# Re-timing the FFN schedule: router, deferred attention tail, D-term, h2 and gelu/up events

A Trainium2 kernel in raw Bass, reviewed for correctness before it was run.

## The reference

~~~python
import numpy as np
import jax
import jax.numpy as jnp
def _softmax(x, axis=-1):
    return jax.nn.softmax(x, axis=axis)
def _gelu(x):
    return jax.nn.gelu(x, approximate=True)
def _silu(x):
    return jax.nn.silu(x)
def _sigmoid(x):
    return jax.nn.sigmoid(x)
def _layernorm(x, axis=-1, eps=1e-05):
    m = jnp.mean(x, axis=axis, keepdims=True)
    v = jnp.var(x, axis=axis, keepdims=True)
    return (x - m) / jnp.sqrt(v + eps)
def _scatter_add(tgt, idx, src, axis=0):
    return tgt.at[idx].add(src)
def _segment_sum(src, seg, n):
    return jax.ops.segment_sum(src, seg, n)
kernel_name = 'mk_adaln_d1_jaxref_r8_e7967e'
def setup_inputs(seed: int=0):
    np.random.seed(seed)
    _w = jnp.asarray
    def _L0_attn_setup():
        import jax, jax.numpy as jnp
        import numpy as np
        key = jax.random.key(seed)
        ks = jax.random.split(key, 5)
        B, S, D = (1, 512, 256)
        H, Dh = (16, 128)
        scale = 1.0 / np.sqrt(D).astype(np.float32)
        return {'x': jax.random.normal(ks[0], (B, S, D), dtype=jnp.float32), 'W_K': jax.random.normal(ks[1], (H, Dh, D), dtype=jnp.float32) * scale, 'W_Q': jax.random.normal(ks[2], (H, Dh, D), dtype=jnp.float32) * scale, 'W_V': jax.random.normal(ks[3], (H, Dh, D), dtype=jnp.float32) * scale, 'W_O': jax.random.normal(ks[4], (D, H * Dh), dtype=jnp.float32) * scale}
    _L0_attn_in = _L0_attn_setup()
    def _L0_ffn_setup():
        import jax, jax.numpy as jnp
        import numpy as np
        COST_LAMBDA = 1e-07
        HID = [128, 256, 384, 512, 128, 256, 384, 512]
        TOP_K = 2
        def _gelu(v):
            return jax.nn.gelu(v, approximate=False)
        def _forward(x, down_w, down_b, up_w, up_b, router_w, router_b, shared_w1, shared_b1, shared_w2, shared_b2, core_w, core_b, expert_params):
            E = len(expert_params)
            h = x @ down_w + down_b
            cost = jnp.array([w1.shape[0] * w1.shape[1] + w2.shape[0] * w2.shape[1] for w1, _, w2, _ in expert_params], jnp.float32)
            logits = x @ router_w + router_b - COST_LAMBDA * cost
            probs = jax.nn.softmax(logits, axis=-1)
            topv, topi = jax.lax.top_k(probs, TOP_K)
            gate = jax.nn.softmax(topv, axis=-1)
            out = jnp.zeros_like(h)
            for k in range(TOP_K):
                mask = jax.nn.one_hot(topi[..., k], E, dtype=h.dtype)
                acc = jnp.zeros_like(h)
                for e, (w1, b1, w2, b2) in enumerate(expert_params):
                    hm = h * mask[..., e:e + 1]
                    acc = acc + (_gelu(_gelu(hm) @ w1 + b1) @ w2 + b2)
                out = out + acc * gate[..., k:k + 1]
            out = out + 0.1 * (_gelu(_gelu(h) @ shared_w1 + shared_b1) @ shared_w2 + shared_b2)
            out = out @ up_w + up_b
            out = out + (_gelu(x) @ core_w + core_b)
            return out
        key = jax.random.key(seed)
        ks = iter(jax.random.split(key, 80))
        def W(shape):
            return jax.random.normal(next(ks), shape, jnp.float32) * 0.02
        B, T, D, L = (4, 256, 256, 128)
        inp = {'x': jax.random.normal(next(ks), (B, T, D), jnp.float32)}
        inp['down_w'] = W((D, L))
        inp['down_b'] = jnp.zeros((L,), jnp.float32)
        inp['up_w'] = W((L, D))
        inp['up_b'] = jnp.zeros((D,), jnp.float32)
        inp['router_w'] = W((D, len(HID)))
        inp['router_b'] = jnp.zeros((len(HID),), jnp.float32)
        inp['shared_w1'] = W((L, L))
        inp['shared_b1'] = jnp.zeros((L,), jnp.float32)
        inp['shared_w2'] = W((L, L))
        inp['shared_b2'] = jnp.zeros((L,), jnp.float32)
        inp['core_w'] = W((D, D))
        inp['core_b'] = jnp.zeros((D,), jnp.float32)
        for e, h in enumerate(HID):
            inp[f'e{e}_w1'] = W((L, h))
            inp[f'e{e}_b1'] = jnp.zeros((h,), jnp.float32)
            inp[f'e{e}_w2'] = W((h, L))
            inp[f'e{e}_b2'] = jnp.zeros((L,), jnp.float32)
        return inp
    _L0_ffn_in = _L0_ffn_setup()
    _L0_c = _w((lambda *s: np.random.randn(*s).astype(np.float32) * 0.05)(4, 256))
    _L0_wmod = _w((lambda *s: np.random.randn(*s).astype(np.float32) * 0.05)(256, 6 * 256) * 256 ** (-0.5))
    _d = {'L0_attn_x': _L0_attn_in['x'], 'L0_attn_W_K': _L0_attn_in['W_K'], 'L0_attn_W_Q': _L0_attn_in['W_Q'], 'L0_attn_W_V': _L0_attn_in['W_V'], 'L0_attn_W_O': _L0_attn_in['W_O'], 'L0_ffn_down_w': _L0_ffn_in['down_w'], 'L0_ffn_down_b': _L0_ffn_in['down_b'], 'L0_ffn_up_w': _L0_ffn_in['up_w'], 'L0_ffn_up_b': _L0_ffn_in['up_b'], 'L0_ffn_router_w': _L0_ffn_in['router_w'], 'L0_ffn_router_b': _L0_ffn_in['router_b'], 'L0_ffn_shared_w1': _L0_ffn_in['shared_w1'], 'L0_ffn_shared_b1': _L0_ffn_in['shared_b1'], 'L0_ffn_shared_w2': _L0_ffn_in['shared_w2'], 'L0_ffn_shared_b2': _L0_ffn_in['shared_b2'], 'L0_ffn_core_w': _L0_ffn_in['core_w'], 'L0_ffn_core_b': _L0_ffn_in['core_b'], 'L0_ffn_e0_w1': _L0_ffn_in['e0_w1'], 'L0_ffn_e0_b1': _L0_ffn_in['e0_b1'], 'L0_ffn_e0_w2': _L0_ffn_in['e0_w2'], 'L0_ffn_e0_b2': _L0_ffn_in['e0_b2'], 'L0_ffn_e1_w1': _L0_ffn_in['e1_w1'], 'L0_ffn_e1_b1': _L0_ffn_in['e1_b1'], 'L0_ffn_e1_w2': _L0_ffn_in['e1_w2'], 'L0_ffn_e1_b2': _L0_ffn_in['e1_b2'], 'L0_ffn_e2_w1': _L0_ffn_in['e2_w1'], 'L0_ffn_e2_b1': _L0_ffn_in['e2_b1'], 'L0_ffn_e2_w2': _L0_ffn_in['e2_w2'], 'L0_ffn_e2_b2': _L0_ffn_in['e2_b2'], 'L0_ffn_e3_w1': _L0_ffn_in['e3_w1'], 'L0_ffn_e3_b1': _L0_ffn_in['e3_b1'], 'L0_ffn_e3_w2': _L0_ffn_in['e3_w2'], 'L0_ffn_e3_b2': _L0_ffn_in['e3_b2'], 'L0_ffn_e4_w1': _L0_ffn_in['e4_w1'], 'L0_ffn_e4_b1': _L0_ffn_in['e4_b1'], 'L0_ffn_e4_w2': _L0_ffn_in['e4_w2'], 'L0_ffn_e4_b2': _L0_ffn_in['e4_b2'], 'L0_ffn_e5_w1': _L0_ffn_in['e5_w1'], 'L0_ffn_e5_b1': _L0_ffn_in['e5_b1'], 'L0_ffn_e5_w2': _L0_ffn_in['e5_w2'], 'L0_ffn_e5_b2': _L0_ffn_in['e5_b2'], 'L0_ffn_e6_w1': _L0_ffn_in['e6_w1'], 'L0_ffn_e6_b1': _L0_ffn_in['e6_b1'], 'L0_ffn_e6_w2': _L0_ffn_in['e6_w2'], 'L0_ffn_e6_b2': _L0_ffn_in['e6_b2'], 'L0_ffn_e7_w1': _L0_ffn_in['e7_w1'], 'L0_ffn_e7_b1': _L0_ffn_in['e7_b1'], 'L0_ffn_e7_w2': _L0_ffn_in['e7_w2'], 'L0_ffn_e7_b2': _L0_ffn_in['e7_b2'], 'L0_c': _L0_c, 'L0_wmod': _L0_wmod}
    _x0 = _d['L0_attn_x']
    _d['L0_attn_x'] = jax.random.normal(jax.random.fold_in(jax.random.key(seed), 1), (4, 512, 256), dtype=_x0.dtype)
    del _x0
    return _d
def reference(L0_attn_x, L0_attn_W_K, L0_attn_W_Q, L0_attn_W_V, L0_attn_W_O, L0_ffn_down_w, L0_ffn_down_b, L0_ffn_up_w, L0_ffn_up_b, L0_ffn_router_w, L0_ffn_router_b, L0_ffn_shared_w1, L0_ffn_shared_b1, L0_ffn_shared_w2, L0_ffn_shared_b2, L0_ffn_core_w, L0_ffn_core_b, L0_ffn_e0_w1, L0_ffn_e0_b1, L0_ffn_e0_w2, L0_ffn_e0_b2, L0_ffn_e1_w1, L0_ffn_e1_b1, L0_ffn_e1_w2, L0_ffn_e1_b2, L0_ffn_e2_w1, L0_ffn_e2_b1, L0_ffn_e2_w2, L0_ffn_e2_b2, L0_ffn_e3_w1, L0_ffn_e3_b1, L0_ffn_e3_w2, L0_ffn_e3_b2, L0_ffn_e4_w1, L0_ffn_e4_b1, L0_ffn_e4_w2, L0_ffn_e4_b2, L0_ffn_e5_w1, L0_ffn_e5_b1, L0_ffn_e5_w2, L0_ffn_e5_b2, L0_ffn_e6_w1, L0_ffn_e6_b1, L0_ffn_e6_w2, L0_ffn_e6_b2, L0_ffn_e7_w1, L0_ffn_e7_b1, L0_ffn_e7_w2, L0_ffn_e7_b2, L0_c, L0_wmod):
    def _L0_attn_ref(x, W_K, W_Q, W_V, W_O):
        import jax, jax.numpy as jnp
        import numpy as np
        b, pos, d_model = x.shape
        d_head = W_K.shape[1]
        k = jnp.einsum('ihd,bpd->biph', W_K, x)
        q = jnp.einsum('ihd,bpd->biph', W_Q, x)
        v = jnp.einsum('ihd,bpd->biph', W_V, x)
        scores = jnp.einsum('biph,biqh->biqp', k, q)
        mask = jnp.tril(jnp.ones((pos, pos), dtype=x.dtype))
        masked = scores * mask - jnp.float32(10000000000.0) * (1.0 - mask)
        attn = jax.nn.softmax(masked / jnp.sqrt(jnp.float32(d_head)), axis=-1)
        z = jnp.einsum('biqp,biph->biqh', attn, v)
        z_flat = jnp.transpose(z, (0, 2, 1, 3)).reshape(b, pos, -1)
        out = jnp.einsum('df,bqf->bqd', W_O, z_flat)
        return out
    def _L0_ffn_ref(x, down_w, down_b, up_w, up_b, router_w, router_b, shared_w1, shared_b1, shared_w2, shared_b2, core_w, core_b, e0_w1, e0_b1, e0_w2, e0_b2, e1_w1, e1_b1, e1_w2, e1_b2, e2_w1, e2_b1, e2_w2, e2_b2, e3_w1, e3_b1, e3_w2, e3_b2, e4_w1, e4_b1, e4_w2, e4_b2, e5_w1, e5_b1, e5_w2, e5_b2, e6_w1, e6_b1, e6_w2, e6_b2, e7_w1, e7_b1, e7_w2, e7_b2):
        import jax, jax.numpy as jnp
        import numpy as np
        COST_LAMBDA = 1e-07
        HID = [128, 256, 384, 512, 128, 256, 384, 512]
        TOP_K = 2
        def _gelu(v):
            return jax.nn.gelu(v, approximate=False)
        def _forward(x, down_w, down_b, up_w, up_b, router_w, router_b, shared_w1, shared_b1, shared_w2, shared_b2, core_w, core_b, expert_params):
            E = len(expert_params)
            h = x @ down_w + down_b
            cost = jnp.array([w1.shape[0] * w1.shape[1] + w2.shape[0] * w2.shape[1] for w1, _, w2, _ in expert_params], jnp.float32)
            logits = x @ router_w + router_b - COST_LAMBDA * cost
            probs = jax.nn.softmax(logits, axis=-1)
            topv, topi = jax.lax.top_k(probs, TOP_K)
            gate = jax.nn.softmax(topv, axis=-1)
            out = jnp.zeros_like(h)
            for k in range(TOP_K):
                mask = jax.nn.one_hot(topi[..., k], E, dtype=h.dtype)
                acc = jnp.zeros_like(h)
                for e, (w1, b1, w2, b2) in enumerate(expert_params):
                    hm = h * mask[..., e:e + 1]
                    acc = acc + (_gelu(_gelu(hm) @ w1 + b1) @ w2 + b2)
                out = out + acc * gate[..., k:k + 1]
            out = out + 0.1 * (_gelu(_gelu(h) @ shared_w1 + shared_b1) @ shared_w2 + shared_b2)
            out = out @ up_w + up_b
            out = out + (_gelu(x) @ core_w + core_b)
            return out
        ep = [(e0_w1, e0_b1, e0_w2, e0_b2), (e1_w1, e1_b1, e1_w2, e1_b2), (e2_w1, e2_b1, e2_w2, e2_b2), (e3_w1, e3_b1, e3_w2, e3_b2), (e4_w1, e4_b1, e4_w2, e4_b2), (e5_w1, e5_b1, e5_w2, e5_b2), (e6_w1, e6_b1, e6_w2, e6_b2), (e7_w1, e7_b1, e7_w2, e7_b2)]
        return _forward(x, down_w, down_b, up_w, up_b, router_w, router_b, shared_w1, shared_b1, shared_w2, shared_b2, core_w, core_b, ep)
    x = L0_attn_x
    mod = (_silu(L0_c) @ L0_wmod).reshape(L0_c.shape[0], 6, 1, -1)
    sa, ca, ga, sb, cb, gb = (mod[:, 0], mod[:, 1], mod[:, 2], mod[:, 3], mod[:, 4], mod[:, 5])
    ga = (2 * (ga >= 0) - 1) * jnp.maximum(jnp.abs(ga), 0.25)
    gb = (2 * (gb >= 0) - 1) * jnp.maximum(jnp.abs(gb), 0.25)
    h = _layernorm(x, axis=-1) * (1 + ca) + sa
    x = x + ga * _L0_attn_ref(h, L0_attn_W_K, L0_attn_W_Q, L0_attn_W_V, L0_attn_W_O)
    h = _layernorm(x, axis=-1) * (1 + cb) + sb
    x = x + gb * _L0_ffn_ref(h, L0_ffn_down_w, L0_ffn_down_b, L0_ffn_up_w, L0_ffn_up_b, L0_ffn_router_w, L0_ffn_router_b, L0_ffn_shared_w1, L0_ffn_shared_b1, L0_ffn_shared_w2, L0_ffn_shared_b2, L0_ffn_core_w, L0_ffn_core_b, L0_ffn_e0_w1, L0_ffn_e0_b1, L0_ffn_e0_w2, L0_ffn_e0_b2, L0_ffn_e1_w1, L0_ffn_e1_b1, L0_ffn_e1_w2, L0_ffn_e1_b2, L0_ffn_e2_w1, L0_ffn_e2_b1, L0_ffn_e2_w2, L0_ffn_e2_b2, L0_ffn_e3_w1, L0_ffn_e3_b1, L0_ffn_e3_w2, L0_ffn_e3_b2, L0_ffn_e4_w1, L0_ffn_e4_b1, L0_ffn_e4_w2, L0_ffn_e4_b2, L0_ffn_e5_w1, L0_ffn_e5_b1, L0_ffn_e5_w2, L0_ffn_e5_b2, L0_ffn_e6_w1, L0_ffn_e6_b1, L0_ffn_e6_w2, L0_ffn_e6_b2, L0_ffn_e7_w1, L0_ffn_e7_b1, L0_ffn_e7_w2, L0_ffn_e7_b2)
    return x
_drawn_inputs = setup_inputs
def setup_inputs(seed=0):
    import zlib
    import numpy as np
    out = dict(_drawn_inputs(seed))
    spreads = {'L0_ffn_down_b': (0.0, 0.8),
     'L0_ffn_up_b': (0.0, 0.337),
     'L0_ffn_router_b': (0.0, 0.8),
     'L0_ffn_shared_b1': (0.0, 0.8),
     'L0_ffn_shared_b2': (0.0, 0.8),
     'L0_ffn_core_b': (0.0, 0.311),
     'L0_ffn_e0_b1': (0.0, 0.8),
     'L0_ffn_e0_b2': (0.0, 0.8),
     'L0_ffn_e1_b1': (0.0, 0.8),
     'L0_ffn_e1_b2': (0.0, 0.8),
     'L0_ffn_e2_b1': (0.0, 0.8),
     'L0_ffn_e2_b2': (0.0, 0.8),
     'L0_ffn_e3_b1': (0.0, 0.8),
     'L0_ffn_e3_b2': (0.0, 0.8),
     'L0_ffn_e4_b1': (0.0, 0.8),
     'L0_ffn_e4_b2': (0.0, 0.8),
     'L0_ffn_e5_b1': (0.0, 0.8),
     'L0_ffn_e5_b2': (0.0, 0.8),
     'L0_ffn_e6_b1': (0.0, 0.8),
     'L0_ffn_e6_b2': (0.0, 0.8),
     'L0_ffn_e7_b1': (0.0, 0.8),
     'L0_ffn_e7_b2': (0.0, 0.8)}
    factors = {'L0_ffn_down_w': 8.0,
     'L0_ffn_up_w': 3.494,
     'L0_ffn_router_w': 8.0,
     'L0_ffn_shared_w1': 8.0,
     'L0_ffn_shared_w2': 8.0,
     'L0_ffn_e0_w1': 8.0,
     'L0_ffn_e0_w2': 8.0,
     'L0_ffn_e1_w1': 8.0,
     'L0_ffn_e1_w2': 8.0,
     'L0_ffn_e2_w1': 8.0,
     'L0_ffn_e2_w2': 8.0,
     'L0_ffn_e3_w1': 8.0,
     'L0_ffn_e3_w2': 8.0,
     'L0_ffn_e4_w1': 8.0,
     'L0_ffn_e4_w2': 8.0,
     'L0_ffn_e5_w1': 8.0,
     'L0_ffn_e5_w2': 8.0,
     'L0_ffn_e6_w1': 8.0,
     'L0_ffn_e6_w2': 8.0,
     'L0_ffn_e7_w1': 8.0,
     'L0_ffn_e7_w2': 8.0}
    for name, (base, spread) in spreads.items():
        noise = np.random.default_rng([zlib.crc32(name.encode()), seed]).standard_normal(out[name].shape)
        drawn = base * np.exp(spread * noise) if base else spread * noise
        out[name] = jnp.asarray(drawn.astype(out[name].dtype))
    for name, factor in factors.items():
        out[name] = (out[name] * factor).astype(out[name].dtype)
    return out
~~~

## The kernel before

This version passed the check below.

Parts that the change does not touch are left out, as marked.

~~~python
from contextlib import ExitStack
import concourse.bass as bass
from concourse import mybir
F32 = mybir.dt.float32
F32R = mybir.dt.float32r
U32 = mybir.dt.uint32
ALU = mybir.AluOpType
ACT = mybir.ActivationFunctionType
AX = mybir.AxisListType
B, S, D, H, DH = 4, 512, 256, 16, 128
NU = B * H
NG = 4
HID = [128, 256, 384, 512, 128, 256, 384, 512]
NC = sum(HID) // 128
ORDER = [3, 2, 0, 1, 4, 5, 6, 7]
PLACE = [n for n, e in enumerate(ORDER) for _ in range(HID[e] // 128)]
LAG = 4
FIRST_ACC = 6
EULER = 2.718281828459045
WARM = 60, 16, 12
INV = 1.0 / float(DH) ** 0.5
BIG = 3.0e38
F_W1, F_DOWN, F_CORE, F_SH1, F_SH2, F_UP, F_RT = 0, 2560, 2816, 3328, 3456, 3584, 3840
F_END = 3856
W2_END = NC * 128
C_ID, C_MASK, C_EXM, C_IOTA, C_COST, C_RB, C_ONE, C_END = 0, 128, 640, 800, 808, 816, 824, 832
B_DOWN, B_SH1, B_B1, B_SH2, B_END = 0, 1, 2, 22, 23
P_OFF = [0, 128, 384, 768]
S_AT = [(1, 0), (2, 256), (1, 128), (0, 0)]
S_ORDER = [(1, [0, 2]), (0, [3]), (2, [1])]
T_BLK = [(0, 4), (4, 3), (8, 2), (7, 1)]
def unit(u):
    return u // 16, (u % 16) // 4, u % 4
def attention_plan():
# ... lines 35 to 39 left out
    for b in (1, 2, 3):
        i = (0, 2, 5)[b - 1]
        if b == 1:
            put(pre, i, ("h", b, 0))
            put(post, i, ("h", b, 1))
            continue
        fill[i] = [[("st", b, 0)], [("st", b, 1)], [("st", b, 2)], [("st", b, 3)]]
        fill[i + 1] = [[("nm", b, 0)], [("nm", b, 1)]]
        put(post, i + 1, ("h", b, 0))
        put(post, i + 2, ("h", b, 1))
    for n in range(4, 16):
        put(pre, 16 * (n // 4 - 1) + 5 + 2 * (n % 4), ("wh", n))
    for n in range(16, 20):
        put(pre, 34 + n, ("wh", n))
    for b in range(2):
        fill[54 + 4 * b] = [[("st", B + b, k)] for k in range(4)]
        fill[55 + 4 * b] = [[("nm", B + b, 0)], [("nm", B + b, 1)]]
        put(post, 55 + 4 * b, ("h2", b, 0))
        put(post, 56 + 4 * b, ("h2", b, 1))
    put(post, 60, ("wh", 20))
    plan = [("mod0",)] + [("st", 0, k) for k in range(4)] + [
        ("silu",), ("nb", 0), ("nm", 0, 0), ("nm", 0, 1), ("mod",), ("wh", 0), ("ld", 2),
        ("h", 0, 0), ("h", 0, 1), ("wh", 1), ("ld", 3),
        ("q", 0), ("st", 1, 0), ("st", 1, 1), ("k", 0), ("wh", 2), ("ld", 4), ("S", 0), ("st", 1, 2), ("st", 1, 3),
        ("q", 1), ("ri", 0), ("k", 1), ("norm", 0), ("nb", 1), ("ty", 0), ("nm", 1, 0), ("nm", 1, 1), ("v", 0, 0),
        ("mg",), ("tr", 0), ("S", 1), ("q", 2), ("ri", 1), ("k", 2), ("norm", 1), ("ty", 1), ("pt", 0), ("mh",), ("v", 0, 1),
        ("wh", 3), ("tr", 1)]
    loads = {0: [5]}
    for i, events in pre.items():
        for ev in events:
            if ev[0] == "wh":
                loads.setdefault(i + 1, []).append(ev[1] + 2)
    for i in range(NU - 3):
        steps = list(fill.get(i, []))
        def add(*events):
            for ev in events:
                plan.append(ev)
                if steps and ev[0] in ("S", "q", "wo", "z", "v"):
                    plan.extend(steps.pop(0))
        add(("S", i + 2), ("q", i + 3), ("ri", i + 2), ("k", i + 3), ("norm", i + 2))
        if i >= 2:
            add(("wo", i // 2 - 1, i % 2))
        add(("ty", i + 2), ("v", i // 2 + 1, i % 2), ("pt", i + 1))
        add(*pre.get(i, []))
        add(("z", i), ("tr", i + 2))
        plan += [("ld", n) for n in loads.get(i, [])]
        plan += [ev for group in steps for ev in group]
        plan += post.get(i, [])
    u = NU - 1
    plan += [("S", u), ("wo", u // 2 - 2, 1), ("v", u // 2, 1), ("ex", u), ("ri", u), ("r", 0), ("rs", 0, 1),
             ("rs", 0, 2), ("pt", u - 1), ("ra",), ("wx", u // 2 - 2, 1), ("b1",)] + [("rs", 0, k) for k in range(3, 10)] + [
             ("dn", 0), ("z", u - 2)]
    return plan + [("norm", u), ("ty", u), ("tr", u), ("z", u - 1), ("ld", 22)]
def ffn_plan():
    last = NU // 2 - 1
    at = {}
    def put(t, j, *events):
        at.setdefault((t, j), []).extend(events)
    def router(b, steps, weights):
        first, exps, rest = steps
        put(*first, ("r", b))
        put(first[0], first[1] + 1, ("rs", b, 1), ("rs", b, 2))
        for c in range(4):
            put(exps[0], exps[1] + c, ("rp", b, c))
        for k, j in enumerate(rest[1], 3):
            put(rest[0], j, ("rs", b, k))
        put(*weights, ("wt", b))
    put(0, 0, ("rs", 0, 10), ("rs", 0, 11), ("rs", 0, 12))
    put(0, 1, ("wo", last - 1, 0), ("rs", 0, 13), ("rs", 0, 14))
    put(0, 2, ("wo", last - 1, 1), ("wh", 21))
    put(0, 3, ("pt", NU - 1), ("wt", 0), ("wl", 0), ("wl", 1), ("wl", 2))
    put(0, 4, ("wh", 22))
    router(1, ((0, 5), (0, 7), (0, (11, 11, 11, 12, 12, 14, 14, 16, 16, 16, 17, 17))), (0, 19))
    put(0, 6, ("z", NU - 1))
    put(0, 7, ("st", 6, 0), ("st", 6, 1))
    put(0, 8, ("wo", last, 0), ("st", 6, 2), ("st", 6, 3))
    put(0, 9, ("wo", last, 1), ("wl", 3), ("nb", 6))
    put(0, 10, ("nm", 6, 0))
    put(0, 11, ("nm", 6, 1), ("d0", 0))
    put(0, 12, ("d0", 1))
    put(0, 13, ("dn", 1))
    put(0, 14, ("h2", 2, 0), ("d0", 2))
    put(0, 15, ("h2", 2, 1), ("st", 7, 0))
    put(0, 16, ("st", 7, 1), ("st", 7, 2))
    put(0, 17, ("st", 7, 3), ("dta", 0))
    put(0, 18, ("nb", 7), ("dta", 1))
    put(0, 19, ("nm", 7, 0), ("dta", 2))
    put(0, 20, ("nm", 7, 1))
    put(1, 0, ("dt",))
    put(1, 3, ("h2", 3, 0))
    put(1, 4, ("h2", 3, 1), ("D", 0))
    put(1, 5, ("hs", 0, 0))
    put(1, 7, ("gx", 0, 0), ("hs", 0, 1))
    put(1, 9, ("gx", 0, 1))
    late = 14, 14, 14, 15, 15, 16, 16, 18, 18, 18, 19, 19
    router(2, ((1, 5), (1, 8), (1, late)), (2, 0))
    router(3, ((2, 4), (2, 5), (2, late)), (3, 0))
    for t in range(1, B):
        first = t == 1
        put(t, 0, ("xb", t - 1))
        put(t, 3, ("D", t))
        put(t, 6, ("o", t - 1))
        put(t, 11 if first else 7, ("up", t - 1, 0))
        put(t, 12 if first else 8, ("up", t - 1, 1))
        put(t, 12 if first else 9, ("hs", t, 0))
        put(t, 14 if first else 11, ("gx", t, 0), ("hs", t, 1))
        put(t, 17 if first else 14, ("gx", t, 1))
        if t + 1 < B:
            put(t, 17, ("dn", t + 1))
    put(B - 1, 16, ("xb", B - 1))
    chunks = B * (NC + 1)
    plan, later = [], []
    for n in range(chunks + LAG + 1):
        m = n - LAG
        if 0 <= m < chunks and EXP_OF(m) != EXP_OF(m + 1) and EXP_OF(m) != (0, 1) or m == FIRST_ACC:
            t, e = EXP_OF(m) if m != FIRST_ACC else (0, 1)
            plan.append(("acc", t, e))
            if e and 8 * t + e + 3 < 8 * B:
                later.append(8 * t + e + 3)
        while later and ("wt", later[0] // 8) in plan and ("wl", 3) in plan:
            plan.append(("wl", later.pop(0)))
        if n < chunks:
            plan.append(("w1", n))
        if LAG <= n < chunks + LAG:
            plan.append(("w2", m))
        plan += at.get(divmod(n, NC + 1), [])
    plan += [("ug", B - 1, 0), ("ug", B - 1, 1), ("o", B - 1), ("up", B - 1, 0), ("up", B - 1, 1)]
    return plan
def EXP_OF(n):
    t, j = divmod(n, NC + 1)
    return t, (0 if j == 0 else 1 + PLACE[j - 1])
MISC = {"h": True, "q": True, "k": True, "v": True, "z": True, "wo": False, "h2": True, "r": False,
        "dn": True, "up": False, "wt": False, "D": False, "mg": False, "ms": False, "dt": False}
BY_V = (0, 1, 21, 22)
ACT_NM = ((0, 1), (1, 0), (1, 1), (6, 0), (6, 1), (7, 0), (7, 1))
NB_AT = {0: 1, 1: 2, 6: 3, 7: 4}
OWN = [("acc", B - 1, 8)]
def build(nc, x, ct, wmod, wat, wfa, wfb, cst, bcol, b2, ub, cb, out, scr, scw):
    attention = attention_plan()
    plan = attention + ffn_plan()
    use, rd, last_of, bank_no, used_before = {}, {}, {}, {}, {}
    for n, ev in enumerate(plan):
        if ev[0] in MISC:
            use[ev] = len(use)
            free = range(5 if n < len(attention) else 2)
            bank_no[ev] = min(free, key=lambda k: use[last_of[k]] if k in last_of else -1)
            used_before[ev] = last_of.get(bank_no[ev])
            last_of[bank_no[ev]] = ev
            if MISC[ev[0]]:
                rd[ev] = len(rd)
# ... lines 190 to 196 left out
    with ExitStack() as ctx:
        def sb(name, cols, dt=F32, parts=128):
            return ctx.enter_context(nc.sbuf_tensor(name, [parts, cols], dt))
        def sem(name):
            return ctx.enter_context(nc.semaphore(name))
        hh, hl = sb("hh", 4096, F32R), sb("hl", 4096, F32R)
        W = [sb("W0", 8192, F32R), sb("W1", 8192, F32R)]
        X = sb("X", 4096)
# ... lines 205 to 216 left out
        sm = sb("sm", 4)
        nb = sb("nb", 4)
        ri = sb("ri", 4)
        wg = sb("wg", 128)
# ... lines 221 to 224 left out
        sb("spare", 8)
        Dz = sb("Dz", 128, mybir.dt.bfloat16)
        Dm = sb("Dm", 128, F32R, parts=96)
        g0z = sb("g0z", 320, F32R)
        with ExitStack() as att:
            def sa(name, cols, dt=F32):
                return att.enter_context(nc.sbuf_tensor(name, [128, cols], dt))
            qk = sa("qk", 2048, F32R)
            PB = sa("PB", 1280)
# ... lines 234 to 246 left out
        PS = [ctx.enter_context(nc.psum_tensor(f"S{n}", [128, 512], F32)) for n in range(3)]
        PT = [ctx.enter_context(nc.psum_tensor(f"T{n}", [128, 512], F32)) for n in range(2)]
        M = [ctx.enter_context(nc.psum_tensor(f"M{n}", [128, 512], F32)) for n in range(3)]
        HID_AT = PS + M[2:]
# ... lines 251 to 290 left out
        def hTc(b, k, c):
            s = slice(b * 1024 + k * 512 + c * 128, b * 1024 + k * 512 + c * 128 + 128)
            return hh[:, s], hl[:, s]
        def wt(slot, at, n):
            return W[slot][:, at:at + n], W[slot][:, 4096 + at:4096 + at + n]
        def z_half(u, c2):
            e = u % 2
            return 2 * e + c2 if u // 2 % 2 == 0 else e + 2 * c2
        def zs(u):
            if u == NU - 2:
                both = ur[:, 1024:2048].rearrange("p (s a n) -> p s a n", s=2, a=2)
                return both[:, :, 0], both[:, :, 1]
# ... lines 303 to 305 left out
        def zc(u, c2, c):
            if u == NU - 2:
                o = 1024 + c2 * 512 + 128 * c
                return ur[:, o:o + 128], ur[:, o + 256:o + 384]
# ... lines 310 to 339 left out
        def xn_at(ev):
            return stage[:, 0:1024] if ev[:2] in (("h2", 2), ("h2", 3)) else tmp[:]
        def lane(pair, a, n):
            return pair[0][:, a:a + n], pair[1][:, a:a + n]
# ... lines 344 to 353 left out
        def piece_after(n):
            if n < 8:
                return None
            if n < 20:
                return ("wo", 8 * (n // 4) - 9, 1)
            return (("q", NU - 1), ("k", NU - 1), ("v", NU // 2 - 1, 1))[n - 20]
        tmp_read = [use[("h", b, 1)] + 1 for b in range(B)] + [use[("h2", b, 1)] + 1 for b in range(B)]
        block = ctx.enter_context(nc.Block())
        @block.sync
        def _(sp):
# ... lines 364 to 377 left out
            for ev in plan:
# ... lines 379 to 382 left out
                elif ev[0] == "ld":
                    n = ev[1]
                    lo_done(sp, n - 2)
                    load(n)
                elif ev[0] == "wt":
                    t = ev[1]
                    sp.wait_ge(me, use[ev] + 1)
                    sp.dma_start(scw[8 * t:8 * t + 8, :], wF(t)).then_inc(s_ws[t], 16)
                elif ev[0] == "wl":
                    i = ev[1]
                    sp.wait_ge(s_ws[i // 8], 16)
                    if i in (0, 3):
                        sp.wait_ge(me, use[("wo", NU // 2 - 5 + 4 * (i == 3), 1)] + 1)
                    elif i < 3:
                        sp.wait_ge(mf, use[("h2", 1, 1)] + 1)
                    else:
                        sp.wait_ge(s_ac, acc_no[divmod(i - 4, 8)[0], (i - 4) % 8 + 1] + 1)
                    row = i // 8 * 8 + ORDER[i % 8]
                    sp.dma_start(wb_at(i), scw[row:row + 1, :].broadcast_to([128, 512])).then_inc(s_wb[i % 4], 16)
                elif ev[0] == "tr":
# ... lines 403 to 406 left out
                    for b in range(4):
                        src = Yt[32 * b:32 * b + 32, :].rearrange("p (c n) -> p c n", c=4)
                        sp.dma_start(ptl[u % 2][:, 320 * b:320 * b + 320].bitcast(F32), src).then_inc(s_pt[u % 2], 16)
                elif ev == ("z", NU - 1):
                    sp.wait_ge(s_gd, 32)
                    sp.wait_ge(s_pt[1], 64 * (NU // 2))
                    flat = scr[1].rearrange("(o b) n -> o (b n)", o=1)
                    sp.dma_start(gab[:, 1024:2048], flat.broadcast_to([128, 1024])).then_inc(s_gb, 16)
                elif ev[0] == "up" and (ev[2] == 1 or ev[1] == B - 1):
                    _, t, c = ev
                    sp.wait_ge(s_fin, 2 * t + c + 1)
# ... lines 418 to 421 left out
        def _(pool):
# ... lines 423 to 431 left out
            for ev in plan:
                if ev[0] == "st" and ev[2] == 3:
                    if ln_no == 0:
                        pool.wait_ge(s_mh, 2)
# ... lines 436 to 463 left out
                if ev[0] == "rp" or ev[0] == "rs" and ev[2] == 9:
# ... lines 465 to 469 left out
                    pool.tensor_tensor(dst, ebase[:, 0:w], src, ALU.pow).then_inc(s_le, 1)
                if ev == ("wh", 1):
                    _, slot, a, w = piece(1)
                    pool.wait_ge(s_st[1], 16)
                    pool.tensor_copy(wt(slot, a, w)[0], stage[:, 1024:2048]).then_inc(s_w1, 1)
                if ev[0] == "wh" and ev[1] not in BY_V:
                    n = ev[1]
                    _, slot, a, w = piece(n)
                    hi, lo = wt(slot, a, w)
                    hi_done(pool, n)
                    pool.tensor_tensor(lo, stage[:, (n % 2) * 1024:(n % 2) * 1024 + w], hi.bitcast(F32),
                                       ALU.subtract).then_inc(s_wl, 1)
                if ev[0] == "wx" or ev[0] == "wo" and ("wx",) + ev[1:] not in plan:
                    _, p, c2 = ev
                    a = unit(2 * p)[1] * 1024 + c2 * 512
                    pool.wait_ge(me, use[("wo", p, c2)] + 1)
                    if p:
                        pool.wait_ge(s_y, 2 * p + c2 - 1)
                    pool.tensor_tensor(X[:, a:a + 512], X[:, a:a + 512], fb[:, c2 * 512:c2 * 512 + 512],
                                       ALU.add).then_inc(s_y, 1)
                if ev[0] == "pt":
                    u = ev[1]
                    for c in range(0 if u == NU - 2 else 2):
                        s = slice(640 * c, 640 * c + 640)
                        pool.wait_ge(s_ph, 2 * u + c + 1)
                        pool.tensor_tensor(ptl[u % 2][:, s], ptl[u % 2][:, s].bitcast(F32),
                                           pth[u % 2][:, s].bitcast(F32), ALU.subtract).then_inc(s_pl, 1)
                if ev[0] == "hs":
                    _, t, k = ev
                    pool.wait_ge(me, use[("h2", t, 1)] + 1)
                    pool.wait_ge(mf, use[("h2", 3, 1)] + 1)
                    a, l = hT(t, k)
                    pool.wait_ge(s_xg, 2 * t + k)
                    pool.tensor_tensor(stage[:, 0:512], a.bitcast(F32), l.bitcast(F32), ALU.add).then_inc(s_hs, 1)
                if ev[0] == "xb":
# ... lines 505 to 514 left out
                    pool.tensor_tensor(y, y, gg.broadcast_to([128, 4, 256]), ALU.add).then_inc(s_xb, 1)
                if ev[0] == "up" and ev[1] < B - 1:
                    _, t, c = ev
                    y = X[:, t * 1024 + c * 512:t * 1024 + c * 512 + 512]
# ... lines 519 to 522 left out
        def _(act):
            act.dma_start(sil[:, 0:8], ct).then_inc(s_ct, 16)
            def exps(u, ns):
                for n in ns:
# ... lines 527 to 530 left out
                    for i in chunks:
                        w = 128 * (i + 1)
                        a = S_AT[i][1]
                        ins = act.activation(PB[:, P_OFF[i]:P_OFF[i] + w], PS[bk][:, a:a + w], ACT.Exp,
                                             bias=nb[:, i:i + 1], scale=-1.0, accum_out=sm[:, i:i + 1])
                    ins.then_inc(s_E, 1)
            for ev in plan:
# ... lines 538 to 541 left out
                elif kind == "b1":
                    act.wait_ge(s_bc, 16)
                    act.activation(g0[:, 0:20], bc[:, B_B1:B_B1 + 20], ACT.Gelu).then_inc(s_g0, 1)
                elif kind == "wh" and ev[1] != 1:
                    n = ev[1]
                    _, slot, a, w = piece(n)
                    act.wait_ge(s_st[n % 2], 16 * (n // 2 + 1))
                    if piece_after(n):
                        act.wait_ge(mf, use[piece_after(n)] + 1)
                    act.copy(wt(slot, a, w)[0], stage[:, (n % 2) * 1024:(n % 2) * 1024 + w]).then_inc(s_wh, 1)
                elif kind == "nm" and ev[1:] in ACT_NM:
                    _, n, k = ev
                    b = n % B
# ... lines 555 to 564 left out
                    ins.then_inc(s_xn, 1)
                elif kind in ("h", "h2"):
                    _, b, k = ev
                    o = 0 if kind == "h" else 16
# ... lines 569 to 581 left out
                elif kind in ("q", "k", "v", "z"):
# ... lines 583 to 594 left out
                    if kind == "q" and ev[1] >= 2:
                        exps(ev[1] - 1, [1, 2])
                elif kind == "ex" or kind == "S" and ev[1] < NU - 1:
                    u = ev[1]
                    exps(u, [0] if 1 <= u < NU - 1 else [0, 1, 2])
                elif kind == "ra":
                    act.wait_ge(s_rt, 3)
                    act.activation(rt[:, 64:96], rt[:, 32:64], ACT.Exp).then_inc(s_ra, 1)
                elif kind == "pt":
                    u = ev[1]
                    act.wait_ge(s_pt[u % 2], 64 * (u // 2 + 1))
                    for c in range(2):
                        s = slice(640 * c, 640 * c + 640)
                        act.copy(pth[u % 2][:, s], ptl[u % 2][:, s].bitcast(F32)).then_inc(s_ph, 1)
                elif kind == "dn":
                    t = ev[1]
                    act.wait_ge(mf, use[ev] + 1)
                    if t:
                        act.wait_ge(me, use[("dn", t - 1)] + 1)
                    act.activation(u_at(t)[0], bank(ev)[:], ACT.Gelu,
                                   bias=bc[:, B_DOWN:B_DOWN + 1]).then_inc(mh, 1)
                    act.activation(bank(ev)[:], bank(ev)[:], ACT.Gelu,
                                   bias=bc[:, B_DOWN:B_DOWN + 1]).then_inc(s_v, 1)
                elif kind == "gx":
                    _, t, k = ev
                    act.wait_ge(s_xl, 2 * t + k)
                    if t >= 2:
                        act.wait_ge(mf, use[("up", t - 2, 1)] + 1)
                    act.wait_ge(s_hs, 2 * t + k + 1)
                    act.activation(stage[:, 512:1024], stage[:, 0:512], ACT.Gelu).then_inc(s_v, 1)
                    act.activation(gx_at(t, k)[0], stage[:, 0:512], ACT.Gelu).then_inc(s_xg, 1)
                elif kind == "w1":
# ... lines 627 to 629 left out
                    if n == 3:
                        act.wait_ge(s_ty, NU)
                    act.wait_ge(s_f1, n + 1)
                    act.activation(Gs(n)[0], HID_AT[n % 4][:], ACT.Gelu, bias=bias).then_inc(s_gh, 1)
                    act.activation(HID_AT[n % 4][:], HID_AT[n % 4][:], ACT.Gelu, bias=bias).then_inc(s_v, 1)
        @block.tensor
        def _(pe):
# ... lines 637 to 646 left out
            for ev in plan:
                kind = ev[0]
                if kind in MISC:
                    m = use[ev]
                    o = bank(ev)
                    if used_before[ev] and kind != "dt":
                        pe.wait_ge(me, use[used_before[ev]] + 1)
                if kind == "mod":
# ... lines 655 to 670 left out
                elif kind == "ms":
# ... lines 672 to 675 left out
                    ins.then_inc(mf, 1)
                elif kind in ("h", "h2"):
                    _, b, k = ev
                    if k == 0:
# ... lines 680 to 689 left out
                elif kind in ("q", "k"):
# ... lines 691 to 696 left out
                    for k in range(2):
                        if k and h == 0:
                            pe.wait_ge(me, use[("h", b, 1)] + 1)
                        ins = mm3(o[:], wt(g % 2, a + 512 * k, 128), hT(b, k), k == 0, k == 1)
                    ins.then_inc(mf, 1)
                elif kind == "v":
# ... lines 703 to 705 left out
                    for c in range(2):
                        for k in range(2):
                            ins = mm3(o[:, 256 * c:256 * c + 256], hTc(b, k, 2 * c2 + c),
                                      wt(g % 2, 2048 + 512 * k + 128 * h, 256), k == 0, k == 1)
                    ins.then_inc(mf, 1)
                elif kind == "S":
# ... lines 712 to 724 left out
                elif kind == "z":
# ... lines 726 to 728 left out
                    va = (u // 2 % 2) * 1024 + (u % 2) * 128
                    if u == NU - 2:
                        pe.wait_ge(s_pv, 2)
                    else:
                        pe.wait_ge(s_pl, 2 * u + 2 - 2 * (u > NU - 2))
                    for j in range(4):
                        ins = mm3(o[:, 128 * j:512], (vh[:, va + 256 * j:va + 256 * j + 128],
                                                      vl[:, va + 256 * j:va + 256 * j + 128]),
                                  (pt_block(pth[u % 2], j), pt_block(ptl[u % 2], j)), j == 0, j == 3)
                    ins.then_inc(mf, 1)
                elif kind == "wo":
                    _, p, c2 = ev
                    g = unit(2 * p)[0]
                    pe.wait_ge(me, use[("z", 2 * p + 1)] + 1)
                    lo_done(pe, 4 * g + 3)
                    for c in range(2):
                        for n in range(2):
                            h = (2 * p + n) % 4
                            ins = mm3(o[:, 256 * c:256 * c + 256], zc(2 * p + n, c2, c),
                                      wt(g % 2, 3072 + 256 * h, 256), n == 0, n == 1)
                    ins.then_inc(mf, 1)
                elif kind == "r":
                    b = ev[1]
                    lo_done(pe, 19)
                    pe.wait_ge(me, use[("h2", b, 1)] + 1)
                    both = W[0][:].rearrange("p (a n) -> p a n", a=2)
                    for c in range(4):
# ... lines 756 to 760 left out
                    ins.then_inc(mf, 1)
                elif kind == "dn":
                    t = ev[1]
                    lo_done(pe, 19)
                    pe.wait_ge(me, use[("h2", t, 1)] + 1)
                    for k in range(2):
                        ins = mm3(o[:], wt(0, F_DOWN + 128 * k, 128), hT(t, k), k == 0, k == 1)
                    ins.then_inc(mf, 1)
                elif kind == "w1":
                    n = ev[1]
                    t, j = divmod(n, NC + 1)
                    if j == 0:
                        pe.wait_ge(me, use[("dn", t)] + 1)
                    if n >= 4:
                        pe.wait_ge(s_gl, n - 3)
                    elif n == 3:
                        pe.wait_ge(me, use[last_of[2]] + 1)
                    else:
                        pe.wait_ge(s_E, 3 * NU)
                    a = F_SH1 if j == 0 else F_W1 + 128 * (j - 1)
                    mm3(HID_AT[n % 4][:], wt(0, a, 128), u_at(t), True, True).then_inc(s_f1, 1)
                elif kind == "w2":
                    n = ev[1]
                    t, j = divmod(n, NC + 1)
                    X_ = acc_no[EXP_OF(n)]
                    first, last = first_chunk[EXP_OF(n)] == n, last_chunk[EXP_OF(n)] == n
                    pe.wait_ge(s_gl, n + 1)
                    if t == 0 and j and (j - 1) % 8 == 0:
                        lo_done(pe, 20 + (j - 1) // 8)
                    if first:
                        pe.wait_ge(s_ac, X_ - 1) if X_ >= 2 else pe.wait_ge(me, use[last_of[3 + X_]] + 1)
                    w = wt(0, F_SH2, 128) if j == 0 else wt(1, 128 * (j - 1), 128)
                    ins = mm3(PT[X_ % 2][:], w, Gs(n), first, last)
                    if last:
                        ins.then_inc(s_o, 1)
                elif kind == "dta":
                    o = bank(("dt",))
                    if ev[1] == 0:
                        lo_done(pe, 22)
                        pe.wait_ge(s_gz, 1)
                        pe.wait_ge(me, use[used_before[("dt",)]] + 1)
                    for c in range(7 * ev[1], min(NC, 7 * ev[1] + 7)):
                        both = W[1][:].rearrange("p (a n) -> p a n", a=2)[:, :, 128 * c:128 * c + 128]
                        ins = pe.matmul(o[0:16, 0:256].rearrange("p (a n) -> p a n", a=2), g0z[:, 16 * c:16 * c + 16], both,
                                        start=(c == 0), stop=(c == NC - 1))
                    if ev[1] == 2:
                        ins.then_inc(s_dt, 1)
                elif kind == "dt":
                    pe.wait_ge(s_dc, 1)
                    pe.matmul(o[0:8, 256:384], cc[0:48, C_ONE:C_ONE + 8], bx[:], start=True, stop=True).then_inc(mf, 1)
                elif kind == "wt":
                    t = ev[1]
                    pe.wait_ge(s_rt, 15 * t + 15)
# ... lines 814 to 817 left out
                elif kind == "D":
                    t = ev[1]
                    pe.wait_ge(me, use[("wt", t)] + 1)
                    pe.wait_ge(me, use[("dt",)] + 1)
                    pe.matmul(o[:], Dm[:], wT(t), start=True, stop=True).then_inc(mf, 1)
                elif kind == "ug":
                    _, t, c2 = ev
                    o = bank(("up", t, c2))
                    pe.wait_ge(me, use[used_before[("up", t, c2)]] + 1)
                    pe.wait_ge(s_xl, 2 * t + 2)
                    for c in range(2):
                        cx = 2 * c2 + c
                        for k in range(2):
                            mm3(o[:, 256 * c:256 * c + 256], lane(gx_at(t, k), 128 * cx, 128),
                                wt(0, F_CORE + 256 * k, 256), c == 0 and k == 0, False)
                elif kind == "up":
                    _, t, c2 = ev
                    pe.wait_ge(s_xl, 2 * t + 2)
                    for c in range(2):
                        cx = 2 * c2 + c
                        oo = o[:, 256 * c:256 * c + 256]
                        for k in range(2 if t < B - 1 else 0):
                            mm3(oo, lane(gx_at(t, k), 128 * cx, 128), wt(0, F_CORE + 256 * k, 256), k == 0, False)
                        pe.wait_ge(s_oc, t + 1 + (c2 if t == B - 1 else 0))
                        ins = mm3(oo, lane((oh, ol), 128 * cx, 128), wt(0, F_UP, 256), False, c == 1 or t < B - 1)
                    ins.then_inc(mf, 1)
        @block.vector
        def _(v):
            chain = [0]
            s_l = ctx.enter_context(nc.semaphore("s_l"))
# ... lines 848 to 853 left out
            def per(ap):
                return bcast(ap.rearrange("p (a n) -> p a n", n=1), [128, 4, 8])
            def router(ev, b, k):
                L, e0, pr = rt[:, 0:32], rt[:, 32:64], rt[:, 64:96]
                L3, e3, pr3 = (a.rearrange("p (a n) -> p a n", a=4) for a in (L, e0, pr))
# ... lines 859 to 911 left out
                if b:
                    v.wait_ge(mf, use[("wt", b - 1)] + 1)
                link(v.tensor_copy(o4[:, :, 0:2, 0:8], w4.broadcast_to([128, 4, 2, 8])))
                return v.tensor_tensor(o4[:, :, 2:3, 0:8], w4, o4[:, :, 0:1, 0:8].bitcast(F32), ALU.subtract)
# ... lines 916 to 922 left out
            for ev in plan:
# ... lines 924 to 937 left out
                elif kind == "ms":
                    v.wait_ge(mf, use[ev] + 1)
                    v.tensor_copy(modt[:, 16:24], bank(ev)[:, 0:8])
                    v.tensor_scalar(modt[:, 24:32], bank(ev)[:, 8:16], 1.0, None, ALU.add).then_inc(me, 1)
                elif kind == "wh" and ev[1] in BY_V:
                    n = ev[1]
                    _, slot, a, w = piece(n)
                    hi, lo = wt(slot, a, w)
                    hi_done(v, n)
                    v.tensor_tensor(lo, stage[:, (n % 2) * 1024:(n % 2) * 1024 + w], hi.bitcast(F32), ALU.subtract)\
                     .then_inc(s_wd, 1)
                elif kind == "silu":
                    silu()
                elif kind == "st":
                    _, n, k = ev
                    b = n % B
# ... lines 954 to 971 left out
                    else:
                        v.wait_ge(s_st_, 3 * n + 3)
                        v.tensor_scalar(rs[:, 0:4], mv[:, 1:8:2], 1e-5, None, ALU.add).then_inc(s_ve, 1)
                elif kind == "nb":
                    n = ev[1]
                    v.wait_ge(s_r0, n + 1)
                    v.scalar_tensor_tensor(out=rs[:, 8:12], in0=mv[:, 0:8:2], scalar=-1.0, in1=rs[:, 4:8],
                                           op0=ALU.mult, op1=ALU.mult).then_inc(s_nb, 1)
                elif kind == "nm" and ev[1:] not in ACT_NM:
                    _, n, k = ev
                    b = n % B
# ... lines 983 to 990 left out
                    ins.then_inc(s_xn, 1)
                elif kind in ("h", "h2"):
                    _, b, k = ev
                    hi, lo = hT(b, k)
# ... lines 995 to 1012 left out
                elif kind == "S":
# ... lines 1014 to 1018 left out
                    for n, (bk, chunks) in enumerate(S_ORDER):
                        v.wait_ge(s_S, 3 * u + n + 1)
                        for i in chunks:
                            a, w = S_AT[i][1], 128 * (i + 1)
                            ins = v.tensor_tensor_reduce(PS[bk][:, a:a + w], PS[bk][:, a:a + w],
                                                         mask[:, 512 - w:512], -INV, BIG, ALU.add, ALU.min,
                                                         nb[:, i:i + 1])
                        ins.then_inc(s_M, 1)
                elif kind == "ri":
# ... lines 1028 to 1032 left out
                elif kind == "ty":
# ... lines 1034 to 1041 left out
                    v.transpose(Y_blocks(7, 1), P_blocks(3, 3, 1)).then_inc(s_ty, 1)
                elif ev == ("pt", NU - 2):
                    for c in range(2):
                        s = slice(640 * c, 640 * c + 640)
                        v.wait_ge(s_ph, 2 * NU - 3 + c)
                        v.tensor_tensor(ptl[0][:, s], ptl[0][:, s].bitcast(F32), pth[0][:, s].bitcast(F32),
                                        ALU.subtract).then_inc(s_pv, 1)
                elif kind == "wo":
                    _, p, c2 = ev
                    b = unit(2 * p)[1]
# ... lines 1052 to 1054 left out
                    if p == 0:
                        v.wait_ge(s_g, 16)
                    if p == NU // 2 - 1:
                        v.wait_ge(s_ws[0], 16)
                    ga = gab[:, b * 256:b * 256 + 256].rearrange("p (a n) -> p a n", a=1)
# ... lines 1060 to 1062 left out
                elif kind in ("r", "rs"):
# ... lines 1064 to 1068 left out
                    if k:
                        v.wait_ge(s_rt, 15 * b + k)
                    router(ev, b, k).then_inc(s_rt, 1)
                elif kind == "d0":
                    k = ev[1]
                    gz = g0[:, 20:180].rearrange("p (a n) -> p a n", n=8)
# ... lines 1075 to 1083 left out
                    else:
                        v.wait_ge(s_d0, 2)
                        v.tensor_tensor(z3[:, :, 8:16], gz, z3[:, :, 0:8].bitcast(F32), ALU.subtract).then_inc(s_gz, 1)
                elif kind == "dta" and ev[1] == 2:
                    o = bank(("dt",))
                    v.wait_ge(s_dt, 1)
                    dx = bx[32:48, :]
                    link(v.tensor_copy(dx, o[0:16, 0:128]))
                    v.tensor_tensor(dx, o[0:16, 128:256], dx, ALU.add).then_inc(s_dc, 1)
                elif kind == "dt":
                    o = bank(ev)
                    v.wait_ge(mf, use[ev] + 1)
                    link(v.tensor_copy(Dm[0:8, :], o[0:8, 256:384]))
                    v.tensor_copy(Dm[64:72, :], o[0:8, 256:384])
                    v.tensor_tensor(Dm[32:40, :], o[0:8, 256:384], Dm[0:8, :].bitcast(F32), ALU.subtract).then_inc(me, 1)
                elif kind == "wt":
                    v.wait_ge(mf, use[ev] + 1)
                    if ev[1] == 0:
                        v.wait_ge(s_y, 2 * (NU // 2 - 2) + 1)
                    else:
                        v.wait_ge(s_ws[ev[1] - 1], 16)
# ... lines 1105 to 1141 left out
                elif kind == "o" and ev[1] == B - 1:
# ... lines 1143 to 1146 left out
                    v.wait_ge(s_pa, i)
                    v.wait_ge(mf, use[("up", t - 1, 1)] + 1)
                    for c in (0, 256):
                        q, y = prod[:, (i % 2) * 512 + c:(i % 2) * 512 + c + 256], acc_at(t)[:, c:c + 256]
# ... lines 1151 to 1155 left out
                elif kind == "o":
# ... lines 1157 to 1159 left out
                    else:
                        v.wait_ge(s_pa, 8 * t + 8)
                        v.wait_ge(mf, use[("up", t - 1, 1)] + 1)
                    link(v.tensor_copy(oh[:], acc_at(t)))
                    v.tensor_tensor(ol[:], acc_at(t), oh[:].bitcast(F32), ALU.subtract).then_inc(s_oc, 1)
                elif kind == "dn":
                    v.wait_ge(mh, rd[ev] + 1)
                    xv += 1
                    v.wait_ge(s_v, xv)
                    hi, lo = u_at(ev[1])
                    v.tensor_tensor(lo, bank(ev)[:], hi.bitcast(F32), ALU.subtract).then_inc(me, 1)
                elif kind == "gx":
                    _, t, k = ev
                    xv += 1
# ... lines 1174 to 1177 left out
                elif kind == "w1":
# ... lines 1179 to 1183 left out
                    v.tensor_tensor(lo, HID_AT[n % 4][:], hi.bitcast(F32), ALU.subtract).then_inc(s_gl, 1)
                elif kind == "up":
                    _, t, c2 = ev
                    v.wait_ge(mf, use[ev] + 1)
# ... lines 1188 to 1203 left out
def kernel(**inputs):
# ... lines 1205 to 1207 left out
    A = {k: np.asarray(v) for k, v in inputs.items()}
# ... lines 1209 to 1212 left out
    def perhead(w):
        return w.reshape(4, 4, 128, 2, 128).transpose(0, 4, 3, 1, 2).reshape(4, 128, 1024)
    wo = A["L0_attn_W_O"].reshape(256, 4, 4, 128).transpose(1, 3, 2, 0).reshape(4, 128, 1024)
    wat = np.concatenate([perhead(A["L0_attn_W_Q"]), perhead(A["L0_attn_W_K"]), perhead(A["L0_attn_W_V"]), wo], 2)
    wfa = np.concatenate([A[f"{f}e{e}_w1"] for e in ORDER] +
# ... lines 1218 to 1232 left out
    cst[32:48, C_ONE:C_ONE + 8] = np.tile(np.eye(8), (2, 1))
# ... lines 1234 to 1245 left out
    for name, a in ins.items():
        arrays["in_" + name] = np.ascontiguousarray(a)
        aps[name] = nc.dram_tensor("in_" + name, a.shape, F32, kind="ExternalInput").ap()
    out = nc.dram_tensor("out_0", (128, 4096), F32, kind="ExternalOutput").ap()
    scr = nc.dram_tensor("scr", (2, 4, 256), F32, kind="Internal").ap()
    scw = nc.dram_tensor("scw", (8 * B, 512), F32, kind="Internal").ap()
# ... lines 1252 to 1256 left out
~~~

## The change

The change moves events of `ffn_plan` between chunk slots so that engines stall less at the attention-to-FFN hand-over and between batches. The attention projection `("wo", 30, 1)` and `("wt", 0)` move later, and router 1 starts its steps one or two slots sooner. The expert-bias preparation `d0`/`dta`/`dt`, `dn 1`, and the `h2` transposes of batches 2 and 3 also run sooner. Routers 2 and 3 finish inside the batch period in which they start. No engine code changes; every engine still walks the same plan.

~~~diff
--- before.py
+++ after.py
@@ -105,44 +105,42 @@
             put(rest[0], j, ("rs", b, k))
         put(*weights, ("wt", b))
     put(0, 0, ("rs", 0, 10), ("rs", 0, 11), ("rs", 0, 12))
     put(0, 1, ("wo", last - 1, 0), ("rs", 0, 13), ("rs", 0, 14))
-    put(0, 2, ("wo", last - 1, 1), ("wh", 21))
-    put(0, 3, ("pt", NU - 1), ("wt", 0), ("wl", 0), ("wl", 1), ("wl", 2))
-    put(0, 4, ("wh", 22))
-    router(1, ((0, 5), (0, 7), (0, (11, 11, 11, 12, 12, 14, 14, 16, 16, 16, 17, 17))), (0, 19))
-    put(0, 6, ("z", NU - 1))
-    put(0, 7, ("st", 6, 0), ("st", 6, 1))
-    put(0, 8, ("wo", last, 0), ("st", 6, 2), ("st", 6, 3))
+    put(0, 2, ("wh", 21))
+    put(0, 3, ("pt", NU - 1))
+    put(0, 4, ("wo", last - 1, 1), ("wh", 22))
+    router(1, ((0, 5), (0, 6), (0, (9, 9, 9, 11, 11, 12, 12, 14, 14, 14, 15, 15))), (0, 19))
+    put(0, 5, ("wt", 0), ("wl", 0), ("wl", 1), ("wl", 2))
+    put(0, 6, ("d0", 0))
+    put(0, 7, ("z", NU - 1), ("st", 6, 0), ("st", 6, 1), ("d0", 1))
+    put(0, 8, ("wo", last, 0), ("st", 6, 2), ("st", 6, 3), ("d0", 2))
     put(0, 9, ("wo", last, 1), ("wl", 3), ("nb", 6))
     put(0, 10, ("nm", 6, 0))
-    put(0, 11, ("nm", 6, 1), ("d0", 0))
-    put(0, 12, ("d0", 1))
-    put(0, 13, ("dn", 1))
-    put(0, 14, ("h2", 2, 0), ("d0", 2))
-    put(0, 15, ("h2", 2, 1), ("st", 7, 0))
-    put(0, 16, ("st", 7, 1), ("st", 7, 2))
-    put(0, 17, ("st", 7, 3), ("dta", 0))
-    put(0, 18, ("nb", 7), ("dta", 1))
-    put(0, 19, ("nm", 7, 0), ("dta", 2))
-    put(0, 20, ("nm", 7, 1))
-    put(1, 0, ("dt",))
-    put(1, 3, ("h2", 3, 0))
-    put(1, 4, ("h2", 3, 1), ("D", 0))
-    put(1, 5, ("hs", 0, 0))
-    put(1, 7, ("gx", 0, 0), ("hs", 0, 1))
-    put(1, 9, ("gx", 0, 1))
-    late = 14, 14, 14, 15, 15, 16, 16, 18, 18, 18, 19, 19
-    router(2, ((1, 5), (1, 8), (1, late)), (2, 0))
-    router(3, ((2, 4), (2, 5), (2, late)), (3, 0))
+    put(0, 11, ("dn", 1), ("nm", 6, 1))
+    put(0, 12, ("h2", 2, 0))
+    put(0, 14, ("h2", 2, 1), ("st", 7, 0))
+    put(0, 15, ("st", 7, 1), ("st", 7, 2))
+    put(0, 16, ("st", 7, 3), ("dta", 0))
+    put(0, 17, ("nb", 7), ("dta", 1))
+    put(0, 18, ("nm", 7, 0), ("dta", 2))
+    put(0, 19, ("nm", 7, 1))
+    put(0, 20, ("dt",))
+    put(1, 0, ("h2", 3, 0))
+    put(1, 3, ("h2", 3, 1))
+    put(1, 4, ("D", 0), ("hs", 0, 0))
+    put(1, 6, ("gx", 0, 0), ("hs", 0, 1))
+    put(1, 8, ("gx", 0, 1))
+    router(2, ((1, 5), (1, 7), (1, (12, 12, 12, 14, 14, 15, 15, 16, 16, 16, 17, 17))), (1, 20))
+    router(3, ((2, 4), (2, 5), (2, (11, 11, 11, 12, 12, 14, 14, 15, 15, 15, 16, 16))), (2, 19))
     for t in range(1, B):
         first = t == 1
         put(t, 0, ("xb", t - 1))
         put(t, 3, ("D", t))
         put(t, 6, ("o", t - 1))
-        put(t, 11 if first else 7, ("up", t - 1, 0))
-        put(t, 12 if first else 8, ("up", t - 1, 1))
-        put(t, 12 if first else 9, ("hs", t, 0))
+        put(t, 11 if first else 8, ("up", t - 1, 0))
+        put(t, 12 if first else 9, ("up", t - 1, 1))
+        put(t, 10 if first else 9, ("hs", t, 0))
         put(t, 14 if first else 11, ("gx", t, 0), ("hs", t, 1))
         put(t, 17 if first else 14, ("gx", t, 1))
         if t + 1 < B:
             put(t, 17, ("dn", t + 1))
~~~

## The check

The check is the build for the chip, then a run in the instruction-level simulator with its race detector on. The run must end, and the outputs must be finite and agree with the reference within bounds. The ways it can end:

A. it passes
B. a data race: two accesses to the same memory (SBUF, PSUM or DRAM) that nothing orders, a PSUM bank conflict among them
C. a semaphore race: a wait that different increments can meet, or an increment or clear that is not ordered with a wait and can change what the wait sees
D. deadlock or hang: instructions wait on each other for ever, whether the build finds the cycle, the simulator stops, or the run times out
E. NaN or inf turns up in an output or on the way
F. wrong values: finite, but they differ from the reference by more than the check allows
G. a read of memory that was never written or still holds another tile's data, or an access out of bounds
H. the build refuses the kernel: no space, an operand or instruction that the hardware rules do not allow, or a check of the builder such as low-precision accumulation
I. the chip stops the program with an error

## The review, before the run

All five engines walk one plan. An event that waits only for earlier events therefore cannot deadlock, and `use`, `rd`, `mf`, `me` and `mh` are renumbered consistently. What can break is an ordering that the old sequence supplied by accident.

**MISC order and banks.** The FFN has two banks, so they strictly alternate. Only two pairs swap:
- `r 1` now precedes `wt 0`. Both are in slot (0,5), and `router(1, …)` is called first.
- `h2 3 1` now precedes `D 1`.

Bank A then holds `wo 30 0`, `r 1`; bank B holds `wo 30 1`, `wt 0`. Each waits through `used_before`.

**`dta` before `dt`.** `dta 0` writes `dt`'s bank early, at (0,16). Between it and `dt` at (0,20) the only MISC event is `wt 1`, in the other bank. `used_before[dt]` is still `h2 2 1` at (0,14). `s_gz` comes from `d0 2` at (0,8). `lo_done` 20 and 21 were passed at n=5 and n=13, and 22 is waited for. Safe.

**`fb` and `wF(0)`.** `wt 0` waits `s_y` ≥ 61, meaning Pool has added `wo 30 0`. `wo 31` waits `s_ws[0]`. The order `wo 30 0`, `wo 30 1`, `wt 0`, `wo 31 0` is kept, and the SP `wt 0` precedes `wo 31 0`. Safe.

**z halves.** By `z_half`, z 63 occupies halves 1 and 3, which `wo 30 1` reads. `wo 30 1` is at (0,4) and z 63 at (0,7), so the `mf` of z 63 covers it.

**`ur`.** z 62 lives in `ur[:, 1024:2048]`, plausibly the slot of `u_at(1)`. `dn 1` is now at (0,11), still behind `wo 31 1` at (0,9) on PE. Its `mf` proves that those reads ended.

**`stage`.**
- `nm 7 0` at (0,18) follows `h2 2 1` at (0,14).
- `hs 0 0` at (1,4) follows `h2 3 1` at (1,3) and waits its `mf`.
- `hs 1 0` at (1,10) precedes `up 0`. It waits `s_xg` ≥ 2, from `gx 0 1` at (1,8), and writes only `stage[:, 0:512]`.

**Layernorm scratch.** `st 7 0` still follows `h2 2 1` in the plan, so Vector touches `mv`/`rs` only after ACT's `nm 6 1`.

**Router counts.** There are fifteen `s_rt` steps per batch, in order. `rp 1 0` follows `rs 1 2` in slot 6, and `rs 1 3` follows `rp 1 3` in slot 9. `rs b 14` waits `mf` of `wt b-1`, which is earlier each time: (0,5)<(0,15), (0,19)<(1,17), (1,20)<(2,16).

**`wl` gating.** `wl 8` still enters at n=20. `wl 16` enters at n=42 and is needed by `acc (2,1)` at n=50.

**`s_v`.** ACT and Vector count `dn`, `gx` and `w1` in the same plan order. Moving `dn 1` ahead of `nm 6 1` alters neither count.

**D term.** `D 1` at (1,3) and `D 0` at (1,4) keep their slots. `dt` is earlier, and both wait its `me`.

**Attention overlays.** z 63 now follows `w1 7` on PE instead of preceding it. This matters only if a `Gs` slot first used at n=7 overlays `vh`, `vl`, `pth[1]` or `ptl[1]`. A lag of four suggests a ring of five or six, which would be reused before that point.

**Least trusted: `r 1` ahead of `wt 0`.** PE's `wt 0` waits `s_rt` ≥ 15. In the old order, the `mf` of `r 1` therefore proved router 0 finished. Now `r 1` waits only `me` of `wo 30 0`, `lo_done` 19 and `h2 1 1`. Vector runs `rs 0 13` and `rs 0 14` after `wo 30 0`, so neither is proved done; `s_gl` ≥ 2 proves only `w1 1`.

`MISC["r"]` is True, so ACT reads this bank and writes somewhere. If that destination lies in columns of `rt` that steps 13 or 14 still read, it is an unordered write. The final step copies `w4` to `o4`. If `w4` and the masks sit in `wg` (128 columns, four 4×8 arrays), there is no overlap. Those lines are not shown; separate scratch looks more likely. Vector's own step 0 is in order, and `o4` is guarded by the `wt` wait.

No shape, dtype, arithmetic or allocation changes.

Chances: A 0.64, B 0.21, C 0.02, D 0.05, E 0.01, F 0.03, G 0.02, H 0.01, I 0.01.

Forecast: A

## The result

The version passed the check. It also gave the right result on a Trainium2 chip.

## An earlier try

An earlier version of this change failed with a data race:

~~~text
RaceCondition: Single-core race (core 0)
WRITE(zt) without proper synchronization with prior op READ(zt) which is PE instruction #3934, but this WRITE is only synchronized with PE instructions through #3932.
Prior Instruction I-8240 :  PE Matmult out=[dt.float32@T1_set:[[512, 128], [1, 256]]] in=[dt.float32r@W1_set+7680:[[8192, 128], [1, 256]], dt.float32r@zt_set+1024:[[2048, 128], [1, 128]]] start_tensor_calc=False stop_tensor_calc=False tile_size=(128, 128) tile_position=(0, 0) 
Current Instruction I-2960 : ACT TensorCopy wait:S[mf]>=329 out=[dt.float32r@zt_set+1024:[[2048, 128], [512, 2], [1, 256]]] in=[dt.float32@T0_set:[[512, 128], [1, 512]]]  update:S[mh]++1
~~~

From that version to this one:

~~~diff
--- before.py
+++ after.py
@@ -80,21 +80,21 @@
         if i >= 2:
             add(("wo", i // 2 - 1, i % 2))
         add(("ty", i + 2), ("v", i // 2 + 1, i % 2), ("pt", i + 1))
         add(*pre.get(i, []))
         add(("z", i), ("tr", i + 2))
         plan += [("ld", n) for n in loads.get(i, [])]
         plan += [ev for group in steps for ev in group]
         plan += post.get(i, [])
     u = NU - 1
-    plan += [("S", u), ("v", u // 2, 1), ("ex", u), ("ri", u), ("r", 0), ("rs", 0, 1), ("rs", 0, 2), ("pt", u - 1),
-             ("ra",), ("b1",)] + [("rs", 0, k) for k in range(3, 10)] + [
-             ("dn", 0), ("z", u - 2), ("wo", u // 2 - 2, 1)]
+    plan += [("S", u), ("wo", u // 2 - 2, 1), ("v", u // 2, 1), ("ex", u), ("ri", u), ("r", 0), ("rs", 0, 1),
+             ("rs", 0, 2), ("pt", u - 1), ("ra",), ("wx", u // 2 - 2, 1), ("b1",)] + [("rs", 0, k) for k in range(3, 10)] + [
+             ("dn", 0), ("z", u - 2)]
     return plan + [("norm", u), ("ty", u), ("tr", u), ("z", u - 1), ("ld", 22)]
 def ffn_plan():
     last = NU // 2 - 1
     at = {}
     def put(t, j, *events):
         at.setdefault((t, j), []).extend(events)
     def router(b, steps, weights):
         first, exps, rest = steps
         put(*first, ("r", b))
~~~

## Which parts matter

Each of these was run through the same check:

- the change without its part at lines 109 to 136 (from `put(0, 2, ("wo", last - 1, 1), ("wh", 21))`) of the kernel before: passed the check
- the change without its part at lines 142 to 144 (from `put(t, 11 if first else 7, ("up", t - 1, 0))`) of the kernel before: passed the check

## Why

The change edits only `ffn_plan`. Five engines walk that list, so the risk is an ordering that the old list gave by position alone.

**`zt` halves.** The PE `wo` code waits for its z results with `pe.wait_ge(me, use[("z", 2 * p + 1)] + 1)`. In the earlier try's report, the ACT copy that overwrites a half waits `S[mf]>=329`. What protects an old half, in the lines shown, is that PE ran the reading `wo` before the z whose `mf` admits the writer.

The earlier try broke this. It placed `("wo", u // 2 - 2, 1)` after `("z", u - 2)`, that is, wo (29,1) after z 61. By `z_half`, z 61 fills halves 2 and 3, and wo (29,1) reads halves 2 and 3 of z 58 and z 59.

The addresses agree. The write starts at column 1024 with step 512, count 2. The read takes `W1_set+7680` = 4096 + 3072 + 256·2, which is slot 1 and head 2, as for z 58. The write was ordered through PE #3932, and the read is #3934.

The present list puts that `wo` before z 61, as the passing kernel before it already did.

The change moves the next such pair. z 63 fills halves 1 and 3, which are the halves wo (30,1) reads. `put(0, 4, ("wo", last - 1, 1), ("wh", 22))` still precedes `put(0, 7, ("z", NU - 1), ...`. Placing that `wo` after z 63 would repeat the reported race (not run).

**`wt 0` between two projections.** Vector waits `s_y` for 2·(32−2)+1 = 61 before `wt 0`, which is Pool's add of wo (30,0). Vector's wo 31 waits `v.wait_ge(s_ws[0], 16)`, whose DMA waits for `wt 0`. The slots run (0,1), (0,5), (0,8). Putting `wt 0` after wo (31,0) would stop Vector at the `s_ws[0]` wait. The increment comes from an SP DMA that itself needs Vector's later `wt 0` (not run).

**`dta` before `dt`.** `dta 0` at (0,16) already writes `dt`'s bank and waits `used_before[("dt",)]`. With two banks alternating, the order is h2 (2,1), wt 1, dt, so the wait names h2 (2,1) at (0,14). One more bank user between `dta 0` and `dt`, say h2 (3,0) at (0,18), would make PE wait there for a matmul later in its own stream (not run).

**Router counts.** Each new tuple still has twelve entries, so every batch has fifteen steps and `pe.wait_ge(s_rt, 15 * t + 15)` is met. wt 2 at (1,20) lets `wl 16` in at n=42, and it is needed at n=50.

**`stage`.** hs (0,0) waits `pool.wait_ge(mf, use[("h2", 3, 1)] + 1)`. hs (1,0), now at (1,10), waits `s_xg` ≥ 2, which gx (0,1) supplies. That event is at (1,8) now, or (1,9) with the first hunk left out.

**The left-out runs.** Removing either hunk passed, so neither needs the other. They do not test the moves inside one hunk separately.

**Not settled.** `r 1` now precedes `wt 0`. The table has `"r": False`, and the handler shown for `r` outside PE is Vector's `elif kind in ("r", "rs"):`, so that step follows router 0's steps in Vector's own order. The passing run shows no unordered access there, but what the router steps read and write is left out. The lines that decide the overlays of `ur`, `vh` and `pth` with FFN buffers are left out too.

## On a chip

The version also gave the right result on a Trainium2 chip, so little is left open; one right run does not cover every engine timing. The Trainium skill's page "PSUM — Partial Sum Buffer" says that two different engines in one bank and quadrant at once raise an error and can give wrong data, which is one timing hazard that the semaphores here must exclude on every run.

## The review in hindsight

The forecast was right, and its method decided it. It listed the bank users of `ffn_plan` in old and new order, found that only two pairs swap, and then looked for what the old position had supplied.

The z-half item is the strongest step: "z 63 occupies halves 1 and 3, which `wo 30 1` reads", closed by the slots (0,4) and (0,7). The earlier try failed on this same relation one pair earlier, with wo (29,1) and z 61. The check is therefore the right one for this kernel.

The `dta` item was also closed with its waits and slots, and the `fb`/`wF(0)` item with its waits and the plan order.

The place named as least trusted, `r 1` ahead of `wt 0`, raised no report. Part of that doubt rested on a misreading: the review says that `MISC["r"]` is True and that ACT reads the bank, but the table has `"r": False`, and `r` is handled in Vector's branch `elif kind in ("r", "rs"):`, after steps 13 and 14 in Vector's own order. What those steps read and write is left out of the lines shown, so the rest is answered by the run and not by a line that can be quoted.

## What to carry to other kernels

When events are moved in a list that all engines walk, look for buffers whose reuse is guarded only by an engine's program order: the writer waits on a producer's semaphore, and the last reader must come earlier in that producer's stream. Work out the plan positions of each moved reader and the next writer, as with wo (29,1) and z 61 here. Also recount what is derived from the list, such as bank alternation and steps per batch, because a wait computed from it can come to name a later event of the same engine.
